# A change to a kernel

A Trainium2 kernel in Tile for eight cores. Each change is traced through the code before it is run; then its result is given, and at the end why.

## The inputs

From the reference program:

~~~python
kernel_name = 'mk_seq_postln_d1_jaxref_r8_b83ff8'
~~~

The reference program's inputs, by name, type and shape, before any split over the cores:

~~~text
L0_attn_x: bfloat16 [16, 256, 128]
L0_attn_Wq: bfloat16 [128, 128]
L0_attn_bq: bfloat16 [128]
L0_attn_Wk: bfloat16 [128, 128]
L0_attn_bk: bfloat16 [128]
L0_attn_Wv: bfloat16 [128, 128]
L0_attn_bv: bfloat16 [128]
L0_attn_Wo: bfloat16 [128, 128]
L0_attn_bo: bfloat16 [128]
L0_attn_head_mask: bfloat16 [16]
L0_ffn_Wfc_s: bfloat16 [128, 512]
L0_ffn_bfc_s: bfloat16 [512]
L0_ffn_Wproj_s: bfloat16 [512, 128]
L0_ffn_bproj_s: bfloat16 [128]
L0_ffn_Wr: bfloat16 [128, 8]
L0_ffn_Wfc: bfloat16 [8, 128, 512]
L0_ffn_bfc: bfloat16 [8, 512]
L0_ffn_Wproj: bfloat16 [8, 512, 128]
L0_ffn_bproj: bfloat16 [8, 128]
~~~

## The kernel

This version passes the check below.

~~~python
import math
import concourse.bass as bass
import concourse.tile as tile
from concourse import mybir
F32 = mybir.dt.float32
BF16 = mybir.dt.bfloat16
U32 = mybir.dt.uint32
ACT = mybir.ActivationFunctionType
ALU = mybir.AluOpType
AX = mybir.AxisListType
D = 128
H = 16
HD = 8
NB = 2
S = 256
E = 8
HID = 512
SHIFT = 75.0
SUM_LIMIT = 1e30
EPS = 1e-5
ORDER = [1, 2, 3, 4, 0, 5, 6, 7, 8]
def input_shard_spec():
    return {"L0_attn_x": (("core_a", "core_b", "hbm"), None, None)}
def kernel(tc, ins, outs):
    nc = tc.nc
    x = ins["L0_attn_x"]
    out = outs[0]
    PS = bass.MemoryType.PSUM
    groups = [list(range(8))]
    def row(name):
        return ins[name][:].rearrange("(o i) -> o i", o=1)
    def col(name):
        return ins[name][:].rearrange("(i o) -> i o", o=1)
    with (
        tc.tile_pool(name="const", bufs=1) as cp,
        tc.tile_pool(name="work", bufs=2) as wp,
        tc.tile_pool(name="pexp", bufs=6) as pp,
        tc.tile_pool(name="hbuf", bufs=3) as hb,
        tc.tile_pool(name="ps_ring", bufs=3, space=PS) as ps_ring,
        tc.tile_pool(name="ps_one", bufs=1, space=PS) as ps_one,
    ):
        gath = [cp.tile([128, 8, 256], BF16, name=f"gath{b}") for b in range(NB)]
        with tc.collective(replica_groups=groups, shared_outs=[g[:] for g in gath], sems=2) as cc:
            xin = cp.tile([128, NB, 2, D], BF16, name="xin")
            wqk = cp.tile([128, 4, D], BF16, name="wqk")
            xr = x.rearrange("b (p t) i -> p b t i", t=2)
            nc.sync.dma_start(out=xin[:, 0], in_=xr[:, 0])
            nc.scalar.dma_start(out=wqk[:, 1], in_=ins["L0_attn_Wk"][:, :])
            nc.sync.dma_start(out=wqk[:, 0], in_=ins["L0_attn_Wq"][:, :])
            bqc = cp.tile([128, 1], BF16, name="bqc")
            with nc.allow_non_contiguous_dma(reason="one column"):
                nc.scalar.dma_start(out=bqc[:], in_=col("L0_attn_bq"))
            nc.sync.dma_start(out=wqk[:, 2], in_=ins["L0_attn_Wv"][:, :])
            bvo = cp.tile([128, 3, D], BF16, name="bvo")
            for t in range(2):
                nc.sync.dma_start(out=bvo[:, t], in_=row("L0_attn_bv").partition_broadcast(128))
            nc.sync.dma_start(out=xin[:, 1], in_=xr[:, 1])
            nc.sync.dma_start(out=wqk[:, 3], in_=ins["L0_attn_Wo"][:, :])
            nc.sync.dma_start(out=bvo[:, 2], in_=row("L0_attn_bo").partition_broadcast(128))
            hmc = cp.tile([128, 1], BF16, name="hmc")
            with nc.allow_non_contiguous_dma(reason="one column"):
                nc.sync.dma_start(
                    out=hmc[:], in_=col("L0_attn_head_mask").to_broadcast([H, HD]))
            wr = cp.tile([128, E], BF16, name="wr")
            wr0 = cp.tile([128, E], BF16, name="wr0")
            wfc = cp.tile([128, E + 1, HID], BF16, name="wfc")
            wf0 = cp.tile([128, E + 1, HID], BF16, name="wf0")
            wpj = cp.tile([128, E + 1, 4, D], BF16, name="wpj")
            nc.sync.dma_start(out=wr[:], in_=ins["L0_ffn_Wr"][:, :])
            nc.sync.dma_start(out=wr0[:], in_=ins["L0_ffn_Wr"][0:1, :].partition_broadcast(128))
            for e0 in (0, 4):
                es = slice(e0 + 1, e0 + 5)
                nc.sync.dma_start(
                    out=wf0[:, es],
                    in_=ins["L0_ffn_Wfc"][e0:e0 + 4, 0:1].rearrange("e o h -> o e h").partition_broadcast(128))
                nc.sync.dma_start(out=wfc[:, es], in_=ins["L0_ffn_Wfc"][e0:e0 + 4].rearrange("e i h -> i e h"))
            nc.sync.dma_start(out=wfc[:, 0], in_=ins["L0_ffn_Wfc_s"][:, :])
            nc.sync.dma_start(out=wf0[:, 0], in_=ins["L0_ffn_Wfc_s"][0:1, :].partition_broadcast(128))
            bpr = cp.tile([E + 1, D], BF16, name="bpr")
            nc.sync.dma_start(out=bpr[E:E + 1, :], in_=row("L0_ffn_bproj_s"))
            nc.sync.dma_start(out=bpr[0:E, :], in_=ins["L0_ffn_bproj"][:, :])
            nc.sync.dma_start(out=wpj[:, 0], in_=ins["L0_ffn_Wproj_s"][:, :].rearrange("(p c) d -> p c d", c=4))
            for e0 in (0, 4):
                nc.sync.dma_start(
                    out=wpj[:, e0 + 1:e0 + 5],
                    in_=ins["L0_ffn_Wproj"][e0:e0 + 4].rearrange("e (p c) d -> p e c d", c=4))
            ident = cp.tile([128, 128], BF16, name="ident")
            ones_sq = cp.tile([128, 128], BF16, name="ones_sq")
            nc.vector.memset(ones_sq[:], 1.0)
            nc.gpsimd.affine_select(
                out=ident[:], in_=ones_sq[:], pattern=[[-1, 128]], compare_op=ALU.is_equal, fill=0.0,
                base=0, channel_multiplier=1,
            )
            zeros = cp.tile([128, 128], BF16, name="zeros")
            nc.vector.memset(zeros[:], 0.0)
            cx = cp.tile([128, 2, 2, 128], BF16, name="cx")
            nc.vector.memset(cx[:].rearrange("p a b c -> p (a b c)"), -1.0 / S)
            for t in range(2):
                nc.vector.tensor_scalar_add(cx[:, t, t], ident[:], -1.0 / S)
            hsel = cp.tile([128, 4], F32, name="hsel")
            nc.vector.tensor_reduce(
                out=hsel[:], in_=ident[:].rearrange("p (g j d) -> p j g d", g=4, j=4), axis=AX.XY, op=ALU.add)
            vm = cp.tile([128, NB, 2, 4, 128], BF16, name="vm")
            for b in range(NB):
                nc.vector.memset(vm[:, b].rearrange("p t j c -> p (t j c)").bitcast(F32), 0.0)
            om = cp.tile([128, 4, 32], BF16, name="om")
            nc.gpsimd.memset(om[:], 0.0)
            for j in range(4):
                nc.gpsimd.memset(om[:, j, 8 * j:8 * j + 8], 1.0)
            bqf = cp.tile([128, 1], F32, name="bqf")
            gates = cp.tile([128, NB, 2, E + 1], F32, name="gates")
            row0 = cp.tile([128, 1], F32, name="row0")
            nrow0 = cp.tile([128, 1], F32, name="nrow0")
            nc.gpsimd.memset(row0[:], 0.0)
            nc.gpsimd.memset(row0[0:1, :], 1.0)
            nc.gpsimd.memset(nrow0[:], 1.0)
            nc.gpsimd.memset(nrow0[0:1, :], 0.0)
            e0row = cp.tile([128, 128], BF16, name="e0row")
            nc.gpsimd.memset(e0row[:], 0.0)
            nc.gpsimd.memset(e0row[0:1, :], 1.0)
            for b in range(NB):
                nc.gpsimd.memset(gates[:, b, :, E:E + 1], 1.0)
            nhalf = cp.tile([128, 2], F32, name="nhalf")
            nc.gpsimd.memset(nhalf[:], -0.5)
            iota8 = cp.tile([128, 8], F32, name="iota8")
            for e in range(E):
                nc.gpsimd.memset(iota8[:, e:e + 1], float(e))
            xT = cp.tile([128, NB, 2, 128], BF16, name="xT")
            xcT = cp.tile([128, NB, 2, 128], BF16, name="xcT")
            wT = cp.tile([128, 4, D], BF16, name="wT")
            qm = cp.tile([128, NB, 4, S], BF16, name="qm")
            kT = cp.tile([128, NB, S], BF16, name="kT")
            qs = cp.tile([128, NB, S], BF16, name="qs")
            x1 = cp.tile([128, NB, 2, D], BF16, name="x1")
            x1T = cp.tile([128, NB, 2, 128], BF16, name="x1T")
            gT = cp.tile([E + 1, NB, 2, 128], BF16, name="gT")
            acc = cp.tile([128, NB, 2, D], F32, name="acc")
            oT = cp.tile([128, NB, S], BF16, name="oT")
            hmf = cp.tile([128, 1], F32, name="hmf")
            dmx = cp.tile([128, 2], F32, name="dmx")
            over = cp.tile([128, 2], BF16, name="over")
            flag = cp.tile([128, 1], mybir.dt.int32, name="flag")
            nacc = cp.tile([128, NB, 2, S], F32, name="nacc")
            dls = [cp.tile([128, 2], F32, name=f"dl{b}") for b in range(NB)]
            eqs = [cp.tile([128, 4, E], F32, name=f"eq{b}") for b in range(NB)]
            gbfs = cp.tile([128, NB, 2, E + 1], BF16, name="gbfs")
            def ring(shape, dtype):
                return ps_ring.tile(shape, dtype, name="ring", tag="ring")
            def one(shape, dtype):
                return ps_one.tile(shape, dtype, name="one", tag="one")
            def two(shape, dtype):
                return ps_one.tile(shape, dtype, name="two", tag="two")
            def ln_stats(src, n):
                st = wp.tile([128, n, 6], F32, name="ln_st")
                mv = wp.tile([128, n, 2], F32, name="ln_mv")
                ve = wp.tile([128, n], F32, name="ln_ve")
                rs = wp.tile([128, n], F32, name="ln_rs")
                for t in range(n):
                    nc.vector.bn_stats(out=st[:, t], in_=src[:, t])
                for t in range(n):
                    nc.vector.bn_aggr(out=mv[:, t], in_=st[:, t])
                nc.vector.tensor_scalar_add(ve[:], mv[:, :, 1], EPS)
                nc.gpsimd.tensor_tensor(rs[:], ve[:], nhalf[:, :n], op=ALU.pow)
                return mv, rs
            def transpose_w(i0, i1, psum):
                pw = psum([128, i1 - i0, D], BF16)
                for i in range(i0, i1):
                    nc.tensor.transpose(pw[:, i - i0], wqk[:, i], ident[:])
                return pw
            def project_x(b, psum):
                pb = psum([128, 384], F32)
                pb2 = psum([128, 384], F32) if b == 0 else pb
                px = pb2[:, 256:384].bitcast(BF16).rearrange("p (t q) -> p t q", t=2)
                pxc = pb[:, 0:256]
                for t in range(2):
                    nc.tensor.transpose(px[:, t], xin[:, b, t], ident[:])
                for t in range(2):
                    nc.tensor.matmul(pxc, lhsT=xin[:, b, t], rhs=cx[:, t], start=(t == 0), stop=(t == 1))
                if b == 0:
                    nc.scalar.copy(xT[:, b], px)
                else:
                    nc.vector.tensor_copy(xT[:, b], px)
                nc.vector.tensor_copy(xcT[:, b], pxc.rearrange("p (t q) -> p t q", t=2))
            def project_qk(b, psum):
                pqk = psum([128, 2, S], F32)
                pqk2 = psum([128, 2, S], F32) if b == 0 else pqk
                pq, pk = pqk[:, 0], pqk2[:, 1]
                nc.tensor.matmul(pq, lhsT=wT[:, 0], rhs=xT[:, b].rearrange("p t q -> p (t q)"), start=True, stop=True)
                nc.tensor.matmul(pk, lhsT=wT[:, 1], rhs=xcT[:, b].rearrange("p t q -> p (t q)"), start=True, stop=True)
                nc.vector.tensor_scalar_add(qs[:, b], pq, bqf[:, 0:1])
                if b == 0:
                    nc.scalar.copy(kT[:, b], pk)
                else:
                    nc.vector.tensor_copy(kT[:, b], pk)
                for j in range(4):
                    nc.vector.tensor_scalar_mul(qm[:, b, j], qs[:, b], hsel[:, j:j + 1])
            def values(b):
                pv = one([128, 2, D], F32)
                for t in range(2):
                    nc.tensor.matmul(pv[:, t], lhsT=xT[:, b, t], rhs=wT[:, 2], start=True, stop=True)
                for j in range(4):
                    nc.vector.tensor_add(
                        vm[:, b, :, j, :].rearrange("p t (g j d) -> p t g j d", g=4, j=4)[:, :, :, j, :],
                        pv[:].rearrange("p t (g j d) -> p t g j d", g=4, j=4)[:, :, :, j, :],
                        bvo[:, 0:2].rearrange("p t (g j d) -> p t g j d", g=4, j=4)[:, :, :, j, :])
            def scores(b, j):
                pss = [ring([128, 2, 2, S], F32) for _ in range(2)]
                for kt in range(2):
                    for g in range(4):
                        nc.tensor.matmul(
                            pss[g // 2][:, g % 2, kt], lhsT=kT[32 * g:32 * g + 32, b, kt * 128:kt * 128 + 128],
                            rhs=qm[32 * g:32 * g + 32, b, j], start=True, stop=True)
                pts = []
                for u in range(2):
                    pt = pp.tile([128, 2, 2, S], BF16, name="pt")
                    nc.scalar.activation(pt[:], pss[u][:], ACT.Exp, bias=-SHIFT, scale=1.0 / math.sqrt(HD))
                    pts.append(pt)
                return pts
            def weigh(b, j, pts, nd):
                for kt in range(2):
                    for w in range(2):
                        for g in range(4):
                            sl = slice(32 * g, 32 * g + 32)
                            nc.tensor.matmul(
                                nd[sl, w], lhsT=vm[:, b, kt, j, sl] if w == 0 else om[:, j],
                                rhs=pts[g // 2][:, g % 2, kt], start=(j == 0 and kt == 0 and w == 0),
                                stop=(j == 3 and kt == 1 and w == 1), skip_group_check=True)
            st_ = {}
            def reciprocals(b, nd, t):
                rd = wp.tile([128, 128], F32, name="rd")
                nc.vector.reciprocal(rd[:], nd[:, 1, t * 128:t * 128 + 128])
                return rd
            def weighted(b, nd, tiles=(0, 1)):
                for t in tiles:
                    ts = slice(t * 128, t * 128 + 128)
                    rd = st_.pop(("rd", b, t), None) or reciprocals(b, nd, t)
                    nc.vector.scalar_tensor_tensor(
                        out=oT[:, b, ts], in0=nd[:, 0, ts], scalar=hmf[:, 0:1], in1=rd[:], op0=ALU.mult, op1=ALU.mult)
            def attn_out(b, psum):
                pr = psum([128, 2, D], F32)
                st_["pr", b] = pr
                for t in range(2):
                    ts = slice(t * 128, t * 128 + 128)
                    nc.tensor.matmul(pr[:, t], lhsT=e0row[:], rhs=bvo[:, 2], start=True, stop=False)
                    nc.tensor.matmul(pr[:, t], lhsT=xT[:, b, t], rhs=ident[:], start=False, stop=False)
                    nc.tensor.matmul(pr[:, t], lhsT=oT[:, b, ts], rhs=wT[:, 3], start=False, stop=True)
            def norm1_stats(b):
                st_["mr", b] = ln_stats(st_["pr", b], 2)
            def norm1(b):
                mv, rs = st_["mr", b]
                for t in range(2):
                    nc.vector.tensor_scalar(
                        out=x1[:, b, t], in0=st_["pr", b][:, t], scalar1=mv[:, t, 0:1], scalar2=rs[:, t:t + 1],
                        op0=ALU.subtract, op1=ALU.mult)
            def flip1(b, psum):
                px1 = psum([128, 2, 128], BF16)
                for t in range(2):
                    nc.tensor.transpose(px1[:, t], x1[:, b, t], ident[:])
                if b == 0:
                    nc.vector.tensor_scalar(
                        out=x1T[:, b], in0=px1[:], scalar1=nrow0[:, 0:1], scalar2=row0[:, 0:1],
                        op0=ALU.mult, op1=ALU.add)
                else:
                    nc.scalar.activation(x1T[:, b], px1[:], ACT.Identity, bias=row0[:, 0:1], scale=nrow0[:, 0:1])
            def route1(b, plg):
                for t in range(2):
                    nc.tensor.matmul(plg[:, t], lhsT=x1T[:, b, t], rhs=wr[:], start=True, stop=True)
                lg = wp.tile([128, 2, E], F32, name="lg")
                nc.vector.tensor_copy(lg[:], plg)
                top = wp.tile([128, 2, 8], F32, name="top")
                idx = wp.tile([128, 2, 8], U32, name="idx")
                for t in range(2):
                    nc.vector.max(out=top[:, t], in_=lg[:, t])
                dl = dls[b]
                nc.vector.tensor_tensor(dl[:], top[:, :, 0], top[:, :, 1], op=ALU.subtract)
                for t in range(2):
                    nc.vector.max_index(out=idx[:, t], in_max=top[:, t], in_values=lg[:, t])
                fi = wp.tile([128, 2, 2], F32, name="fi")
                nc.vector.tensor_copy(fi[:], idx[:, :, 0:2])
                eq = eqs[b]
                nc.vector.tensor_tensor(
                    eq[:], iota8[:].unsqueeze(1).to_broadcast([128, 4, E]),
                    fi[:].rearrange("p t i -> p (t i)").unsqueeze(2).to_broadcast([128, 4, E]), op=ALU.is_equal)
            def route_tanh(b):
                th = wp.tile([128, 2], F32, name="th")
                nc.scalar.activation(th[:], dls[b][:], ACT.Tanh, scale=0.5)
                st_["rt", b] = (th, eqs[b])
            def route2(b, eng):
                th, eq = st_["rt", b]
                gg = wp.tile([128, 2, 2], F32, name="gg")
                for i in range(2):
                    eng.tensor_scalar(out=gg[:, :, i], in0=th[:], scalar1=0.5 - i, scalar2=0.5,
                                            op0=ALU.mult, op1=ALU.add)
                eng.tensor_tensor(
                    eq[:], eq[:], gg[:].rearrange("p t i -> p (t i)").unsqueeze(2).to_broadcast([128, 4, E]), op=ALU.mult)
                eqv = eq[:].rearrange("p (t i) e -> p t i e", i=2)
                eng.tensor_tensor(gates[:, b, :, 0:E], eqv[:, :, 0], eqv[:, :, 1], op=ALU.add)
                eng.tensor_copy(gbfs[:, b], gates[:, b])
            def route3(b, pg):
                for t in range(2):
                    nc.tensor.transpose(pg[:, t], gbfs[:, b, t], ident[:])
                nc.scalar.copy(gT[:, b], pg)
            def largest_sum(b):
                nc.vector.tensor_reduce(out=dmx[:, b:b + 1], in_=nds[b][:, 1], axis=AX.X, op=ALU.max)
                nc.vector.tensor_scalar(out=over[:, b:b + 1], in0=dmx[:, b:b + 1], scalar1=SUM_LIMIT, scalar2=None,
                                        op0=ALU.is_gt)
            def range_flag(psum):
                pf = psum([128, 1], F32)
                for b in range(NB):
                    nc.tensor.matmul(pf[:], lhsT=ones_sq[:], rhs=over[:, b:b + 1], start=(b == 0), stop=(b == 1))
                nc.vector.tensor_copy(flag[:], pf[:])
            def attend_with_max():
                rs8 = 1.0 / math.sqrt(HD)
                with tc.For_i(0, NB) as b:
                    nc.vector.memset(nacc[:, bass.ds(b, 1)], 0.0)
                    with tc.For_i(0, 4) as j:
                        qj = wp.tile([128, S], BF16, name="qj")
                        kj = wp.tile([128, S], BF16, name="kj")
                        vj = wp.tile([128, 2, 128], BF16, name="vj")
                        oj = wp.tile([128, 32], BF16, name="oj")
                        nc.gpsimd.tensor_copy(qj[:].unsqueeze(1).unsqueeze(1), qm[:, bass.ds(b, 1), bass.ds(j, 1), :])
                        nc.gpsimd.tensor_copy(kj[:].unsqueeze(1), kT[:, bass.ds(b, 1)])
                        for kt in range(2):
                            nc.gpsimd.tensor_copy(vj[:, kt].unsqueeze(1).unsqueeze(1),
                                                  vm[:, bass.ds(b, 1), kt, bass.ds(j, 1), :])
                        nc.gpsimd.tensor_copy(oj[:].unsqueeze(1), om[:, bass.ds(j, 1)])
                        pt2 = [pp.tile([128, 2, 2, S], BF16, name="pt") for _ in range(2)]
                        for g in range(4):
                            gs = slice(32 * g, 32 * g + 32)
                            for t in range(2):
                                ts = slice(t * 128, t * 128 + 128)
                                sc = one([128, S], F32)
                                nc.tensor.matmul(sc[:], lhsT=qj[gs, ts], rhs=kj[gs, :], start=True, stop=True)
                                mx = wp.tile([128, 1], F32, name="mx")
                                nc.vector.tensor_reduce(out=mx[:], in_=sc[:], axis=AX.X, op=ALU.max)
                                nc.vector.tensor_scalar_mul(mx[:], mx[:], -rs8)
                                pe = wp.tile([128, S], BF16, name="pe")
                                nc.scalar.activation(pe[:], sc[:], ACT.Exp, bias=mx[:, 0:1], scale=rs8)
                                ppt = one([128, 2, 128], BF16)
                                for kt in range(2):
                                    nc.tensor.transpose(ppt[:, kt], pe[:, kt * 128:kt * 128 + 128], ident[:])
                                nc.vector.tensor_copy(pt2[g // 2][:, g % 2, :, ts], ppt[:])
                        nd = one([128, 2, S], F32)
                        for kt in range(2):
                            for w in range(2):
                                for g in range(4):
                                    sl = slice(32 * g, 32 * g + 32)
                                    nc.tensor.matmul(
                                        nd[sl, w],
                                        lhsT=vj[:, kt, sl] if w == 0 else oj[:],
                                        rhs=pt2[g // 2][:, g % 2, kt], start=(kt == 0 and w == 0),
                                        stop=(kt == 1 and w == 1), skip_group_check=True)
                        nc.vector.tensor_add(nacc[:, bass.ds(b, 1)], nacc[:, bass.ds(b, 1)],
                                             nd[:].unsqueeze(1))
                weighted(0, nacc[:, 0])
                nc.vector.tensor_copy(nds[1][:], nacc[:, 1])
            def redo():
                attend_with_max()
                attn_out(0, one)
                norm1_stats(0)
                norm1(0)
                flip1(0, one)
                hidden_gelu(hidden_in(0, ORDER[0], hps[0]), hts[0])
                hidden_in(0, ORDER[1], hps[1])
                hidden_in(0, ORDER[2], hps[2])
            def hidden_in(b, e, hp=None):
                hp = hp or ring([128, 4, S], F32)
                for c in range(4):
                    nc.tensor.matmul(hp[:, c], lhsT=wfc[:, e].rearrange("p (m c) -> p c m", c=4)[:, c], rhs=x1T[:, b].rearrange("p t q -> p (t q)"),
                                     start=True, stop=True)
                return hp
            def hidden_gelu(hp, ht=None):
                ht = ht or hb.tile([128, 4, S], BF16, name="ht")
                nc.scalar.activation(ht[:], hp[:], ACT.Gelu_apprx_tanh)
                return ht
            def expert_out(b, k, ht, psum, route=None, bank=None):
                e = ORDER[k]
                if (b, k) == (NB - 1, E):
                    yp = [ring([128, D], F32)[:] for _ in range(2)]
                else:
                    bank = bank or psum([128, 4, D], F32)
                    yp = bank[:, 0:2]
                    yp = yp if e == 0 else [yp[:, t] for t in range(2)]
                for t in range(2):
                    if e == 0:
                        nc.tensor.matmul(yp[:, t], lhsT=gT[:, b, t], rhs=bpr[:], start=True, stop=False)
                    for c in range(4):
                        nc.tensor.matmul(yp[:, t] if e == 0 else yp[t], lhsT=ht[:, c, t * 128:t * 128 + 128], rhs=wpj[:, e, c],
                                         start=(c == 0 and e != 0), stop=(c == 3))
                if route is not None:
                    route3(route, bank[0:E + 1, 2].bitcast(BF16).rearrange("p (t q) -> p t q", t=2))
                so_far = x1 if k == 0 else acc
                if e == 0:
                    nc.vector.tensor_add(acc[:, b], yp, so_far[:, b])
                else:
                    for t in range(2):
                        nc.vector.scalar_tensor_tensor(
                            out=acc[:, b, t], in0=yp[t], scalar=gates[:, b, t, e - 1:e], in1=so_far[:, b, t],
                            op0=ALU.mult, op1=ALU.add)
            def norm2_stats(b):
                st_["mr2", b] = ln_stats(acc[:, b], 2)
            def finish(b):
                mv, rs = st_["mr2", b]
                y = cp.tile([128, 2, D], BF16, name=f"y{b}")
                for t in range(2):
                    (nc.gpsimd if b == NB - 1 and t == 1 else nc.vector).tensor_scalar(
                        out=y[:, t], in0=acc[:, b, t], scalar1=mv[:, t, 0:1], scalar2=rs[:, t:t + 1],
                        op0=ALU.subtract, op1=ALU.mult)
                inc = cc.remote_dma_broadcast_einops(
                    gath[b][:], y[:].rearrange("p t d -> p (t d)"), remote_sem=cc.sems[b], repeat="R p f -> S p R f")
                cc.wait_inc(cc.sems[b], inc, acquire=[gath[b][:]])
                nc.sync.dma_start(
                    out=out.rearrange("(r b) (p t) d -> p b r (t d)", b=NB, t=2)[:, b], in_=gath[b][:])
            scrap = two([128, 512], F32)
            def busy(n):
                for _ in range(n):
                    nc.tensor.matmul(scrap[:, 0:128], lhsT=ones_sq[:], rhs=ones_sq[:], start=True, stop=True)
            def hold(nd):
                nc.tensor.matmul(nd[:].rearrange("p w s -> p (w s)"), lhsT=zeros[:],
                                 rhs=cx[:].rearrange("p a b c -> p (a b c)"), start=False, stop=False,
                                 skip_group_check=True)
            pts = {}
            nds = {}
            hps = {}
            hts = {}
            def S_(u):
                pts[u] = scores(u // 4, u % 4)
            def AV(u):
                if u % 4 == 0:
                    nds[u // 4] = two([128, 2, S], F32)
                elif u < 6:
                    hold(nds[u // 4])
                weigh(u // 4, u % 4, pts[u], nds[u // 4])
            def H_(n):
                if n < 2 * (E + 1):
                    hps[n] = hidden_in(n // (E + 1), ORDER[n % (E + 1)])
                    hts[n] = hidden_gelu(hps[n])
            def Y_(n, route=None, bank=None):
                b, k = divmod(n, E + 1)
                expert_out(b, k, hts[n], ring if n == 1 else one if n % 2 == 0 else two, route, bank)
            def wT_vo(i):
                pw = transpose_w(i, i + 1, one)
                nc.vector.tensor_copy(wT[:, i], pw[:, 0])
            nc.gpsimd.tensor_tensor(wr[:], wr[:], wr0[:], op=ALU.subtract)
            def difference(order):
                for e in order:
                    nc.gpsimd.tensor_tensor(wfc[:, e], wfc[:, e], wf0[:, e], op=ALU.subtract)
            def bias_rows(e0):
                if e0 == 0:
                    nc.sync.dma_start(out=wfc[0:1, 0], in_=row("L0_ffn_bfc_s"))
                else:
                    nc.sync.dma_start(
                        out=wfc[0:1, e0:e0 + 4],
                        in_=ins["L0_ffn_bfc"][e0 - 1:e0 + 3, :].rearrange("(o e) h -> o e h", o=1))
            ET = mybir.EngineType
            with tc.manual_schedule(engines={ET.PE, ET.DVE, ET.Activation, ET.Pool}):
                difference(ORDER[:5])
                bias_rows(1)
                bias_rows(0)
                busy(18)
                pw = transpose_w(0, 2, ring)
                nc.vector.tensor_copy(bqf[:], bqc[:])
                nc.scalar.copy(wT[:, 0:2], pw[:])
                busy(2)
                project_x(0, ring)
                busy(5)
                project_qk(0, ring)
                busy(5)
                S_(0)
                wT_vo(2)
                values(0)
                busy(5)
                S_(1)
                project_x(1, one)
                AV(0)
                S_(2)
                project_qk(1, one)
                AV(1)
                S_(3)
                values(1)
                AV(2)
                S_(4)
                wT_vo(3)
                nc.vector.tensor_copy(hmf[:], hmc[:])
                AV(3)
                largest_sum(0)
                weighted(0, nds[0])
                S_(5)
                scrap = one([128, 512], F32)
                for _ in range(4):
                    nc.tensor.matmul(scrap[:], lhsT=zeros[:], rhs=cx[:].rearrange("p a b c -> p (a b c)"),
                                     start=True, stop=True)
                S_(6)
                attn_out(0, one)
                norm1_stats(0)
                difference(ORDER[5:])
                bias_rows(5)
                AV(4)
                S_(7)
                AV(5)
                norm1(0)
                AV(6)
                flip1(0, one)
                AV(7)
                largest_sum(1)
                H_(0)
                range_flag(one)
                hps[1] = hidden_in(0, ORDER[1])
                hps[2] = hidden_in(0, ORDER[2])
                with tc.If(nc.values_load(flag[0:1, 0:1]) != 0, preferred_fallthrough_block=False):
                    redo()
                bank0 = one([128, 4, D], F32)
                st_["rd", 1, 0] = reciprocals(1, nds[1], 0)
                hts[1] = hidden_gelu(hps[1])
                route1(0, bank0[:, 3, 0:2 * E].rearrange("p (t e) -> p t e", t=2))
                route_tanh(0)
                hts[2] = hidden_gelu(hps[2])
                weighted(1, nds[1])
                route2(0, nc.gpsimd)
                Y_(0, bank=bank0)
                H_(3)
                Y_(1)
                H_(4)
                Y_(2, route=0)
                H_(5)
                attn_out(1, ring)
                norm1_stats(1)
                Y_(3)
                H_(6)
                norm1(1)
                Y_(4)
                H_(7)
                Y_(5)
                flip1(1, ring)
                H_(8)
                Y_(6)
                H_(9)
                route1(1, ring([128, 2, E], F32)[:])
                Y_(7)
                route_tanh(1)
                H_(10)
                route2(1, nc.gpsimd)
                Y_(8)
                H_(11)
                norm2_stats(0)
                Y_(9)
                H_(12)
                Y_(10)
                H_(13)
                Y_(11, route=1)
                H_(14)
                finish(0)
                Y_(12)
                H_(15)
                for n in range(13, 18):
                    Y_(n)
                    H_(n + 3)
                norm2_stats(1)
                finish(1)
~~~

## The check

Each version is built for the chip and then run in the instruction-level simulator with its race detector on. The run must end, and the outputs must be finite and agree with the reference within bounds. A version can fail by a data race, a semaphore race, a deadlock, NaN or inf, wrong values, a read of memory that it has not written, or a refusal by the build. The simulator fills memory that was never written with NaN and refuses most reads of bytes that still belong to an earlier tile. Tile gives a tile its slot at its first write; tiles of one tag take their slots in the order in which the code first writes them, while other ready work may be reordered; a deadlock over slots is found when the kernel is built.

## Change 1, to the kernel above

~~~diff
--- before.py
+++ after.py
@@ -120,8 +120,6 @@
             nc.gpsimd.memset(e0row[0:1, :], 1.0)
             for b in range(NB):
                 nc.gpsimd.memset(gates[:, b, :, E:E + 1], 1.0)
-            nhalf = cp.tile([128, 2], F32, name="nhalf")
-            nc.gpsimd.memset(nhalf[:], -0.5)
             iota8 = cp.tile([128, 8], F32, name="iota8")
             for e in range(E):
                 nc.gpsimd.memset(iota8[:, e:e + 1], float(e))
@@ -153,14 +151,12 @@
             def ln_stats(src, n):
                 st = wp.tile([128, n, 6], F32, name="ln_st")
                 mv = wp.tile([128, n, 2], F32, name="ln_mv")
-                ve = wp.tile([128, n], F32, name="ln_ve")
                 rs = wp.tile([128, n], F32, name="ln_rs")
                 for t in range(n):
                     nc.vector.bn_stats(out=st[:, t], in_=src[:, t])
                 for t in range(n):
                     nc.vector.bn_aggr(out=mv[:, t], in_=st[:, t])
-                nc.vector.tensor_scalar_add(ve[:], mv[:, :, 1], EPS)
-                nc.gpsimd.tensor_tensor(rs[:], ve[:], nhalf[:, :n], op=ALU.pow)
+                nc.gpsimd.tensor_scalar(out=rs[:], in0=mv[:, :, 1], scalar1=EPS, scalar2=-0.5, op0=ALU.add, op1=ALU.pow)
                 return mv, rs
             def transpose_w(i0, i1, psum):
                 pw = psum([128, i1 - i0, D], BF16)
@@ -373,12 +369,12 @@
                 ht = ht or hb.tile([128, 4, S], BF16, name="ht")
                 nc.scalar.activation(ht[:], hp[:], ACT.Gelu_apprx_tanh)
                 return ht
-            def expert_out(b, k, ht, psum, route=None, bank=None):
+            def expert_out(b, k, ht, psum, route=None):
                 e = ORDER[k]
                 if (b, k) == (NB - 1, E):
                     yp = [ring([128, D], F32)[:] for _ in range(2)]
                 else:
-                    bank = bank or psum([128, 4, D], F32)
+                    bank = psum([128, 4, D], F32)
                     yp = bank[:, 0:2]
                     yp = yp if e == 0 else [yp[:, t] for t in range(2)]
                 for t in range(2):
@@ -403,7 +399,7 @@
                 mv, rs = st_["mr2", b]
                 y = cp.tile([128, 2, D], BF16, name=f"y{b}")
                 for t in range(2):
-                    (nc.gpsimd if b == NB - 1 and t == 1 else nc.vector).tensor_scalar(
+                    nc.vector.tensor_scalar(
                         out=y[:, t], in0=acc[:, b, t], scalar1=mv[:, t, 0:1], scalar2=rs[:, t:t + 1],
                         op0=ALU.subtract, op1=ALU.mult)
                 inc = cc.remote_dma_broadcast_einops(
@@ -435,9 +431,9 @@
                 if n < 2 * (E + 1):
                     hps[n] = hidden_in(n // (E + 1), ORDER[n % (E + 1)])
                     hts[n] = hidden_gelu(hps[n])
-            def Y_(n, route=None, bank=None):
+            def Y_(n, route=None):
                 b, k = divmod(n, E + 1)
-                expert_out(b, k, hts[n], ring if n == 1 else one if n % 2 == 0 else two, route, bank)
+                expert_out(b, k, hts[n], ring if n == 0 else one if n % 2 == 1 else two, route)
             def wT_vo(i):
                 pw = transpose_w(i, i + 1, one)
                 nc.vector.tensor_copy(wT[:, i], pw[:, 0])
@@ -509,15 +505,14 @@
                 hps[2] = hidden_in(0, ORDER[2])
                 with tc.If(nc.values_load(flag[0:1, 0:1]) != 0, preferred_fallthrough_block=False):
                     redo()
-                bank0 = one([128, 4, D], F32)
                 st_["rd", 1, 0] = reciprocals(1, nds[1], 0)
                 hts[1] = hidden_gelu(hps[1])
-                route1(0, bank0[:, 3, 0:2 * E].rearrange("p (t e) -> p t e", t=2))
+                route1(0, one([128, 2, E], F32)[:])
                 route_tanh(0)
                 hts[2] = hidden_gelu(hps[2])
                 weighted(1, nds[1])
                 route2(0, nc.gpsimd)
-                Y_(0, bank=bank0)
+                Y_(0)
                 H_(3)
                 Y_(1)
                 H_(4)
~~~

### Trace

1. The diff, hunk by hunk.
 - Setup: the SBUF tile `nhalf` [128,2] F32 and its Pool memset go.
 - `ln_stats`: tag `ln_ve` goes; the DVE add and the Pool `tensor_tensor` pow become one `nc.gpsimd.tensor_scalar` from `mv[:, :, 1]` into `rs`.
 - `expert_out`: parameter `bank` goes; `bank = psum([128, 4, D], F32)` always.
 - `finish`: both `y` halves are normalised on DVE.
 - `Y_`: tags become ring for n=0, `one` for odd n, `two` for even n; before, ring for n=1, `one` for even, `two` for odd.
 - Schedule: `bank0` goes; `route1(0, ...)` takes its own `one` tile [128,2,E] F32; `Y_(0)` takes no bank.

2. Removed names. `nhalf` was read only by the old pow line, `ve` only by the same pair of lines, and `bank0` only by `route1(0` and `Y_(0, bank=bank0)`. All those reads are gone. `bank` inside `expert_out` is a local assigned in the else branch; the route line reads it only when `route is not None`, for n=2 and n=11, and neither is (b,k)=(1,8). No name is left unbound.

3. The new Pool instruction. Its input is `mv`, a `wp` tile in SBUF, so the Trainium skill's ban on GpSimd touching PSUM is not met; that `st_["pr", b]` is in PSUM matters, within `ln_stats`, only to `bn_stats`, which stays on DVE. Shapes: `mv[:, :, 1]` is [128,2] with step 2 (8 bytes), `rs` is [128,2]. Both scalars are immediates. Pow on Pool was used by the old line, and two-op `tensor_scalar` on Pool by `route2`. The exact support of add-then-pow on Pool as a pair is not stated by the Trainium skill; no printed line restricts it. Value: (var + 1e-5)^-0.5, the same quantity, finite for var ≥ 0.

4. Does Pool read `mv` before DVE writes it? `bn_aggr` writes `mv[:, t]` for t=0 and 1, mean and variance, and Tile records that write against the Pool read and produces the wait. The DVE consumers `norm1` and `finish` read `rs` after Pool writes it, again a tracked dependency. Fields not written by `bn_aggr`: the tile is [128,n,2], and both entries are written. Closed.

5. Rotation of `ln_mv` and `ln_rs`, two slots. Calls in code order: stats(0), redo's stats(0), stats(1), norm2(0), norm2(1). At the fifth, the slot needed is that of stats(1), whose last reader is `norm1(1)`, issued long before. The pair of norm2(0) is read by `finish(0)`, ahead of `norm2_stats(1)`. Pool now also reads `mv`, but that read feeds `rs`, which precedes the same DVE readers. No cycle arises.

6. `finish` on DVE: `y[:, t]` for t=0,1, inputs `acc`, `mv`, `rs` all SBUF, start partition 0. The broadcast reads both halves through `y[:]`. A tracked write by DVE replaces one by Pool. `cc.sems` counts are untouched.

7. PSUM space. The ring slot is 2·2·256·4 = 4096 bytes, two banks, times 3 = 6 banks. `one` and `two` are 2048 bytes each. The total is 8 banks, unchanged; `[128,2,E]` and `[128,4,D]` fit in a bank.

8. Ring order around the change. At the If the ring holds hps[0], hps[1], hps[2]. Is the fourth tile, now `Y_(0)`, stuck? hps[0] is last touched by `redo()`, inside the If, so it frees once the If is over. `H_(3)` then needs hps[1], freed by `hts[1] = hidden_gelu(hps[1])` on ACT, printed earlier. `H_(4)` needs hps[2], freed by `hts[2]`, also earlier. `H_(5)` needs Y_(0)'s bank, freed by its two DVE ops. `attn_out(1, ring)` needs H_(3)'s slot, freed by its gelu. `H_(6)` takes H_(4)'s, `H_(7)` takes H_(5)'s, `flip1(1, ring)` takes the attention tile's after `norm1(1)`. Every release stands earlier in code order.

9. Could DVE fail to reach the ops of Y_(0)? They read `gates`, written by `route2(0, nc.gpsimd)`; Pool waits on `th` from `route_tanh(0)`, placed on ACT before gelu of hps[2]; that waits on `dls[0]` from route1 on DVE. PE issues route1's matmuls before Y_(0). `weighted(1, nds[1])` stands on DVE ahead of Y_(0) and waits for `AV(7)` and for redo's copy into `nds[1]`, both earlier. The chain is forward throughout.

10. Tag `one`. Sequence: `pf` of `range_flag`, redo's tiles inside the If, route1's tile, Y_(1), Y_(3), and so on. `pf` is released by the copy into `flag`, needed before the branch anyway. Route1's tile is released by `nc.vector.tensor_copy(lg[:], plg)`, which DVE issues before Y_(0)'s ops. Both route1 matmuls have `start=True, stop=True` on disjoint columns, and nothing accumulates across them, so the bank-wide bit clear does not matter.

11. Tag `two`. Is Y_(2) allowed while `nds[1]` lives? Readers of `nds[1]`: `reciprocals(1, nds[1], 0)`, then `weighted(1, nds[1])`, and redo's copy into it. All precede Y_(2), and all are DVE accesses the slot release tracks. The rd tile for t=0 is saved in `st_` and is popped in `weighted`; that part is unchanged.

12. Middle and last trips. Y_(2, route=0) now sits in `two`: `bank[0:9, 2]` is 512 bytes, 256 BF16, viewed as [9,2,128]. The transposes clear the bank's bits, but both yp groups have already ended with `stop=(c == 3)`, and data is kept, as the Trainium skill's PSUM page states (bits, not data, are cleared). Each transpose writes 128 even contiguous elements, aligned pairs. `gT[0]` is read at n=4. Y_(11) does the same in `one` and `gT[1]` is read at n=13. Y_(16) uses `two`, Y_(17) two ring tiles as before.

13. At e == 0 (n=4 in `two`, n=13 in `one`), each yp[:, t] group opens with `start=True`, and t=0 completes before t=1 opens, so no open group loses its bits.

14. `ht` rotation, three buffers: H_(3) needs hts[0]'s slot, freed by Y_(0) on PE, issued before H_(3). H_(6) needs hts[3], freed by Y_(3). Unchanged by the tags.

15. Weighing. No slot cycle, stale read or lost partial sum was found. The riskiest new access is Y_(0)'s ring tile taking hps[0]'s slot right after the If; redo's last use inside the block and the earlier gelus of hps[1] and hps[2] close it. The remaining doubt is the Pool add-pow pair as an operand form. The forecast is a pass.

Verdict before the run: it passes the check (chance of passing: 88 in 100).

### Result

The version was refused by the build.

~~~text
AssertionError: tensor_scalar on nc.gpsimd: op0=add and op1=pow must each be one of bypass, add, subtract, mult, max, min, is_equal, is_gt, is_ge, is_le, is_lt, the Pool engine's TENSOR_SCALAR op set (neuron-cc: NCC_IXCG966 "Instruction engine check failed (Pool)"; a bit-vector op pair is a Vector-engine-only form there, NCC_IBIR766). not_equal and the bit-vector ops run on nc.vector.tensor_scalar; divide, pow, mod and abs_max on neither engine's tensor_scalar
~~~

## Trying a fix

The message refuses a `tensor_scalar` on `nc.gpsimd` with op0=add and op1=pow. The only such line is the new one in `ln_stats`, which change 1 put in place of a DVE add and a Pool `tensor_tensor` with `op=ALU.pow`. The listed Pool set holds add but not pow, and the message says that pow runs on neither engine's `tensor_scalar`, so moving the pair to DVE would not help. `route2` uses mult and add and `finish` uses subtract and mult, all in that set, so no other printed `tensor_scalar` needs mending. A repair can give pow as a `tensor_tensor` with an exponent tile, as the passing kernel did. That brings back `nhalf`. The add can stay on Pool and write into `rs`, so `ve` stays removed and DVE stays free of it.

~~~diff
--- before.py
+++ after.py
@@ -121,4 +121,6 @@
             for b in range(NB):
                 nc.gpsimd.memset(gates[:, b, :, E:E + 1], 1.0)
+            nhalf = cp.tile([128, 2], F32, name="nhalf")
+            nc.gpsimd.memset(nhalf[:], -0.5)
             iota8 = cp.tile([128, 8], F32, name="iota8")
             for e in range(E):
@@ -157,5 +159,6 @@
                 for t in range(n):
                     nc.vector.bn_aggr(out=mv[:, t], in_=st[:, t])
-                nc.gpsimd.tensor_scalar(out=rs[:], in0=mv[:, :, 1], scalar1=EPS, scalar2=-0.5, op0=ALU.add, op1=ALU.pow)
+                nc.gpsimd.tensor_scalar(out=rs[:], in0=mv[:, :, 1], scalar1=EPS, scalar2=None, op0=ALU.add)
+                nc.gpsimd.tensor_tensor(rs[:], rs[:], nhalf[:, :n], op=ALU.pow)
                 return mv, rs
             def transpose_w(i0, i1, psum):
~~~

Pool's `tensor_scalar` now holds only add, which the message allows, and pow has the `tensor_tensor` form of the passing kernel. The in-place write of `rs` is ordered by Tile, and `norm1` and `finish` wait for the later write. `nhalf` adds 32 bytes per partition once padded, a size that fitted before. The remaining risk is a fault in the new PSUM tags that the refusal hid; their slots all free at earlier lines, so a pass is likely. Chance of passing: 88 in 100.

The patched version passed the check.

The run confirms that the build accepts add in Pool's `tensor_scalar` and pow in `tensor_tensor`, and that the changed PSUM tags and DVE-only `finish` pass with them; the patched version was not run on a chip. The patch cures the fault for the check. It gives up the single fused instruction and the removal of `nhalf`; `ve` stays removed and the add stays on Pool. No hunk was tested alone.

## Why change 1 failed

The deciding rule is the builder's own and comes from the message: each op of a Pool `tensor_scalar` has to be in its listed set, whatever the operands hold. Before the change these lines were protected because the exponent reached the power as a tensor operand, `nhalf[:, :n]`, and the addition of `EPS` was a separate instruction. Neither the schedule nor the data has any part in it.

On a chip. The build refuses this version, so no program exists and nothing reaches a chip.

The trace in hindsight. Step 3 went wrong. It reached the faulty instruction and said "Pow on Pool was used by the old line, and two-op `tensor_scalar` on Pool by `route2`", joining two different instruction forms into one that had not been seen. It then wrote "no printed line restricts it" and let the lack of a rule stand as clearance.

The printed code held a strong hint: a tile `nhalf` of constant -0.5 existed only to express a constant exponent as a tensor, which a scalar immediate would otherwise have made needless, and the add of `EPS` stood as an instruction of its own. The op list is named only by the message, so the hint alone could not prove the refusal.

Step 15 did name this pair as the remaining doubt, yet called the ring tile of `Y_(0)` the riskiest access. The PSUM and tag steps were not tested by the refused build; the patched version keeps the changed tags and passed. Step 11's list of the readers of `nds[1]` is incomplete: it leaves out `largest_sum(1)`, which reads `nds[1][:, 1]` on DVE, and it counts redo's copy, which is a write. Both precede `Y_(2)`, so its conclusion is not affected.

To carry over. When a change puts an op into a `tensor_scalar` on Pool, for example by folding in a `tensor_tensor` pow with a constant tensor, check each op against the Pool `tensor_scalar` op set, since legality in one instruction form does not carry to another. A constant tile that an immediate could replace may be there because of that limit.
